# A change to a kernel

A Trainium2 kernel in raw Bass. Each change is traced through the code before it is run; then its result is given, and at the end why.

## The inputs

The reference program's inputs, by name, type and shape:

~~~text
x: float32 [8, 1024, 512]
cond_1024: float32 [8, 512]
L0_cond_Wqkv: float32 [512, 1536]
L0_cond_bqkv: float32 [1536]
L0_cond_Wproj: float32 [512, 512]
L0_cond_bproj: float32 [512]
L0_cond_W1: float32 [512, 2048]
L0_cond_b1: float32 [2048]
L0_cond_W2: float32 [2048, 512]
L0_cond_b2: float32 [512]
L0_cond_Wt: float32 [512, 3072]
L0_cond_bt: float32 [3072]
L0_cond_g1: float32 [512]
L0_cond_be1: float32 [512]
L0_cond_g2: float32 [512]
L0_cond_be2: float32 [512]
L1_cond_w_proj: float32 [1024, 512]
L1_cond_b_proj: float32 [1024]
L1_cond_rms_weight: float32 [512]
~~~

## The kernel

This version passes the check below. Parts that the changes do not touch are left out, as marked.

~~~python
import numpy as np
from contextlib import ExitStack
import concourse.bass as bass
from concourse import mybir
def build_block(nc, t, out):
    fp32 = mybir.dt.float32
    fp32r = mybir.dt.float32r
    ALU = mybir.AluOpType
    ACT = mybir.ActivationFunctionType
    AX = mybir.AxisListType
    B, L, D = t["x"].shape
    P = 128
    H, HD = 16, 32
# ... lines 14 to 17 left out
    NCH = L // CH
    TT = CH // P
    NG = H * HD // P
    GH = P // HD
    KT = L // P
    LN_EPS, RMS_EPS, Q_EPS = 1e-5, 1e-6, 1e-5
    SCALE = float(HD) ** -0.5
# ... lines 25 to 30 left out
    PARTS = 3 * HD
    ROWS = PARTS + 2
    NU = B * NG * NCH
    NGRP = B * NG
    PER_B = NG * NCH
    N_MAX = GH * TT * NCH
    ORDER = ("mgsamsmsmVVwmsmssmmsmVsmmmsssmVssmmsmssmsmsVss"
             "mmssVtDsr!psmVVnmmsmssmjsmjjjmssmjmmjsjjmmjjjsj")
    POOL_ORDER = "-1-3A-7Bl56"
    LAST = KT - 1
    LEAD = N_MAX - ORDER.split("!")[0].count("m")
    PV_LAG = 2
# ... lines 43 to 50 stand in the diff
    TR, SIDE, MM = (0, 1), 2, (3, 4, 5, 6, 7)
    SMAX, ST, PV_BANK, DEN_BANK = (0, 1, 2), (3, 4, 5), 6, 7
    ACC, TR2, UP = (0, 1, 2, 3), (4, 5), (6, 7)
    whole = ExitStack()
    with whole:
        def sem(name):
            return whole.enter_context(nc.semaphore(name))
        def sems(name, n):
# ... lines 59 to 79 left out
                for lo, hi in cuts:
                    if holes and holes[-1][1] == lo:
                        holes[-1][1] = hi
                    else:
                        holes.append([lo, hi])
        keep = Region()
        ident = keep("ident", [P, P])
        ones = keep("ones", [P, HD])
# ... lines 88 to 93 stand in the diff
        wqkv_hi = s1("wqkv_hi", [P, KD, 3 * D], fp32r)
        wqkv_lo = s1("wqkv_lo", [P, KD, 3 * D], fp32r)
        h_full = [s1(f"h_full{i}", [P, CH]) for i in range(2)]
        hT = [(s1(f"hT_hi{i}", [P, KD, CH], fp32r), s1(f"hT_lo{i}", [P, KD, CH], fp32r))
              for i in range(2)]
        qk_out = [s1(f"qk_out{i}", [P, 2, CH], fp32r) for i in range(3)]
        v_out = [s1(f"v_out{i}", [P, D]) for i in range(3)]
        bv = s1("bv", [P, D])
# ... lines 102 to 109 left out
        siluT = s0("siluT", [P, KD, HD])
# ... lines 111 to 131 left out
        k_stack = [early("k_stack0", [ROWS, GH, L], fp32r)]
        q_stack = [None, early("q_stack1", [ROWS, GH, CH], fp32r)]
        v_group = [early("v_group0", [P, KT, P])]
        q_stack[0] = early("q_stack0", [ROWS, GH, CH], fp32r)
        max_part = early("max_part", [P, N_MAX])
        max_q = early("max_q", [P, GH * TT])
        negmax_hi = early("negmax_hi", [GH * TT, P], fp32r)
        negmax_lo = early("negmax_lo", [GH * TT, P], fp32r)
        probs_own = [early("probs0", [P, GH, CH])]
# ... lines 141 to 145 left out
        k_stack.append(s2("k_stack1", [ROWS, GH, L], fp32r))
        q_stack.append(s2("q_stack2", [ROWS, GH, CH], fp32r))
        probs_own += [s2(f"probs{kt}", [P, GH, CH]) for kt in range(1, KT - ROTATING)]
        probs_round = [s2(f"probs_round{i}", [P, GH, CH]) for i in range(ROTATING)]
# ... lines 150 to 156 left out
        den_inv = project_region("den_inv", [P, CH // HD])
        weighted = [project_region(f"weighted{i}", [P, CH]) for i in range(2)]
        last = Region(top=True)
        gate1_bias = last("gate1_bias", [P, D])
        s2.close()
        early.close()
        s3 = Region()
        w_raw_region = Region(top=True)
        w_raw = [w_raw_region(f"w_raw{i}", [P, HB * D]) for i in range(3)]
        x1 = [last("x1_0", [P, TT, D])]
        xn_mlp = last("xn2", [P, TT, D])
        w1_hi, w1_lo, w2_hi, w2_lo = [], [], [], []
        def piece_buffers(count):
            for n in range(len(w1_hi), len(w1_hi) + count):
                w1_hi.append(s3(f"w1_hi{n}", [P, KD, HB * P], fp32r))
                w1_lo.append(s3(f"w1_lo{n}", [P, KD, HB * P], fp32r))
                w2_hi.append(s3(f"w2_hi{n}", [P, HB, D], fp32r))
                w2_lo.append(s3(f"w2_lo{n}", [P, HB, D], fp32r))
        piece_buffers(NPC // 2)
        h_hi = s3("h2_hi", [P, KD, CH], fp32r)
        h_lo = s3("h2_lo", [P, KD, CH], fp32r)
        g_full = [s3(f"g_full{i}", [P, CH]) for i in range(2)]
# ... lines 179 to 187 stand in the diff
        piece_buffers(NPC - NPC // 2)
        w_raw_region.close()
        x1.append(s3("x1_1", [P, TT, D]))
        y_out = [s3(f"y_out{i}", [P, D]) for i in range(2)]
        rms_eps = s3("rms_eps", [P, 1])
        rms_root = s3("rms_root", [P, TT + 1])
        psum = whole.enter_context(nc.psum_tensor("psum", [P, 8, 512], fp32))
        qk_dram = nc.dram_tensor("qk_parts", (B, 2, 2 * D, L), fp32, kind="Internal").ap()
# ... lines 196 to 210 left out
        act_wprojhi, dve_wprojlo = sem("act_wprojhi"), sem("dve_wprojlo")
        a_cond, a_vec, a_bv, a_wtg = sem("a_cond"), sem("a_vec"), sem("a_bv"), sem("a_wt_gate")
        a_wt, a_wraw, a_x = sems("a_wt", 3), sems("a_wraw", KD), sems("a_x", 2)
        a_qk, a_v = sems("a_qk", 3), sems("a_v", 3)
        a_rowb, a_rows, a_wp, a_cq, a_ob = (sem("a_row_bias"), sem("a_rows"), sem("a_wp"),
                                            sem("a_cq"), sem("a_out_bias"))
        a_wproj = sem("a_wproj")
        pe_smax, dve_smax, dve_gather = sem("pe_smax"), sem("dve_smax"), sem("dve_gather")
# ... lines 219 to 224 stand in the diff
        act_ahi, pool_alo, pe_proj2, dve_gated = (sem("act_ahi"), sem("pool_alo"),
                                                  sem("pe_proj2"), sem("dve_gated"))
        a_k, a_q, a_m, a_vg = sems("a_k", 2), sems("a_q", 3), sems("a_m", 3), sems("a_vg", 2)
        a_gated, a_g = sems("a_gated", 2), sems("a_g", 2)
        a_pair = {"A": sem("a_pair01"), "B": sem("a_pair23")}
        a_wr, act_w12, pool_w12 = sems("a_wr", 3), sem("act_w12"), sem("pool_w12")
        a_x1, a_g1b, a_r3, a_y = sems("a_x1", 2), sem("a_gate1_bias"), sem("a_rows3"), sems("a_y", 2)
        a_gr, pool_x1 = sem("a_gated_read"), sem("pool_x1")
        dve_norm2, act_sqrt2, dve_xn2 = sem("dve_norm2"), sem("act_sqrt2"), sem("dve_xn2")
# ... lines 234 to 255 left out
            return step - 8 if step < 13 else step - 14 if step >= 19 else None
        def piece_of(n):
            return (n + 1) * P > RAW
        def probs(u, kt):
            if kt < KT - ROTATING:
                return probs_own[kt]
            return probs_round[(u + kt) % ROTATING]
        POOL_STEPS = [(what, POOL_ORDER[i - 1:i] == "-") for i, what in enumerate(POOL_ORDER)
# ... lines 264 to 271 stand in the diff
            for name, at, n in (("bt", 0, 24), ("g1", 24, 4), ("be1", 28, 4), ("g2", 32, 4),
                                ("be2", 36, 4), ("bqkv", 40, 8), ("b1", 48, KM)):
                sp.dma_start(vec_rows[at:at + n, :],
                             t[name][0:n * P].rearrange("(n p) -> n p", p=P)).then_inc(a_vec, 16)
            wt_view = t["Wt"].rearrange("(k p) n -> p k n", p=P)
            sp.dma_start(wt[0][:, :, 0:D], wt_view[:, :, 0:D]).then_inc(a_wt[0], 16)
            sp.dma_start(wt[0][:, :, D:2 * D], wt_view[:, :, D:2 * D]).then_inc(a_wt[2], 16)
            for k in range(KD):
# ... lines 280 to 326 left out
        def sp_side(sp, k):
            if k in (2, 3):
# ... lines 329 to 332 left out
                for n, src in enumerate((t["bt"][bt_at:bt_at + D], t[bias][0:D])):
# ... lines 334 to 338 left out
            elif k == 5:
# ... lines 340 to 346 left out
                for n, src in enumerate((t["b_proj"][0:D], t["b_proj"][D:2 * D],
# ... lines 348 to 371 left out
        def load_keys(sp, G):
            b, g = divmod(G, NG)
            at = D + g * P
            for n, part in enumerate((0, 1, 0)):
                sp.dma_start(
                    k_stack[G % 2][n * HD:(n + 1) * HD, :, :].bitcast(fp32),
                    qk_dram[b, part, at:at + P, :].rearrange("(h d) t -> d h t", h=GH)
# ... lines 379 to 384 left out
        def load_q(sp, u):
            G, h = divmod(u, NCH)
            b, g = divmod(G, NG)
            for n, part in enumerate((0, 0, 1)):
                sp.dma_start(
                    q_stack[u % 3][n * HD:(n + 1) * HD, :, :].bitcast(fp32),
                    qk_dram[b, part, g * P:(g + 1) * P, h * CH:(h + 1) * CH]
                    .rearrange("(h d) t -> d h t", h=GH)).then_inc(a_q[u % 3], 16)
        def send_max(sp, u):
            sp.wait_ge(dve_neghi, u + 1)
            sp.wait_ge(dve_smax, ring_of_send(u) + 1)
            if u >= 3:
                sp.wait_ge(pe_st, (u - 2) * 32)
            for n, m in enumerate((negmax_hi, negmax_lo)):
# ... lines 399 to 404 left out
        def three_pass(pe, dst, terms, between=None):
            last = None
            for n, (lh, ll, rh, rl) in enumerate(terms):
# ... lines 408 to 411 left out
                last = pe.matmul(dst, ll, rh, start=False, stop=n == len(terms) - 1)
            return last
# ... lines 414 to 423 left out
        def pe_norm_rows(pe, half, n):
# ... lines 425 to 435 left out
            for k in range(KD):
                i = pe.matmul(psum[k * HD:(k + 1) * HD, bank, :], siluT[:, k, :],
# ... lines 438 to 505 left out
        def pe_maximum(pe, at):
            u, n = divmod(at.n, N_MAX)
            if u >= NU:
# ... lines 509 to 516 left out
            if at.turn >= 3:
                pe.wait_ge(dve_smax, at.turn - 2)
# ... lines 519 to 522 left out
        def pe_send_max(pe, at, u):
            pe.wait_ge(dve_smax, at.turn - 2)
            pe.wait_ge(dve_gather, u + 1)
            pe.transpose(psum[0:GH * TT, SMAX[at.turn % 3], 0:P], max_q[:, :],
                         ident[:, :]).then_inc(pe_smax, 1)
            at.turn += 1
        def pe_stage1(pe, at):
# ... lines 530 to 540 left out
            for c in range(NC):
                hi, lo = hT[c % 2]
                last = c == NC - 1
                for j in range(3 * KD):
# ... lines 545 to 553 left out
                    if last and j == 1:
# ... lines 555 to 560 left out
                    else:
                        if last and j == 2 * KD:
# ... lines 563 to 566 left out
                    if last and 1 <= j <= KD:
                        early()
                    if n >= len(MM):
                        three_pass(pe, psum[:, bank1(n), :], terms,
                                   early if last and j else None).then_inc(pe_proj1, 1)
                    if KD <= j < 2 * KD and not last:
# ... lines 573 to 592 left out
        def act_stage1(act):
# ... lines 594 to 605 left out
            for c in range(NC):
                last = c == NC - 1
                if last:
# ... lines 609 to 612 left out
                for j in range(2 * KD):
# ... lines 614 to 624 left out
                    if j >= KD and not last:
# ... lines 626 to 656 left out
        def dve_normalise(dve, c):
            x_tile = x_bufs[c % 2]
# ... lines 659 to 661 left out
            for i in range(TT):
                s = dve.bn_stats(stats[:, i, :], x_tile[:, i, :])
# ... lines 664 to 676 left out
            for i in range(TT):
                s = dve.tensor_scalar(xn[:, i, :], x_tile[:, i, :], moments[:, i, 0:1],
# ... lines 679 to 827 left out
        def dve_maximum(dve, at):
            u, n = divmod(at.n, N_MAX)
            if u >= NU:
# ... lines 831 to 835 left out
            dve.reduce_max(max_part[:, n:n + 1], psum[:, SMAX[at.turn % 3], :],
                           AX.X).then_inc(dve_smax, 1)
            at.turn += 1
            if n == N_MAX - 1:
                dve.wait_ge(dve_smax, at.turn)
# ... lines 841 to 845 left out
        def dve_send_max(dve, at, u):
# ... lines 847 to 850 left out
            dve.tensor_scalar(negmax_hi[:, :], psum[0:GH * TT, bank, 0:P], -1.0, None,
                              ALU.mult).then_inc(dve_neghi, 1)
            dve.wait_ge(dve_neghi, u + 1)
            dve.scalar_tensor_tensor(negmax_lo[:, :], psum[0:GH * TT, bank, 0:P], -1.0,
                                     negmax_hi[:, :].bitcast(fp32), ALU.mult,
                                     ALU.subtract).then_inc(dve_smax, 1)
            at.turn += 1
        def dve_stage1(dve, at):
            dve.wait_ge(pool_const, 2)
            dve.tensor_reduce(fold[:, :], ident[:, :].rearrange("p (k b) -> p b k", b=HD)[:, 0:B, :],
# ... lines 861 to 877 left out
            def early(count):
                for _ in range(count):
                    if at.n < N_MAX + LEAD:
                        dve_maximum(dve, at)
            for c in range(NC):
                last = c == NC - 1
                if last:
# ... lines 885 to 889 left out
                for j in range(2 * KD):
                    n = c * 2 * KD + j
                    if last and j:
# ... lines 893 to 903 left out
                    if j >= KD and not last:
# ... lines 905 to 907 left out
                if last:
                    dve_send_max(dve, at, 0)
                for i in range(TT):
                    n = c * TT + i
                    if last:
# ... lines 913 to 920 left out
        def pool_stage1(pool):
# ... lines 922 to 927 left out
            pool.memset(ones[:, :], 1.0).then_inc(pool_const, 1)
# ... lines 929 to 943 left out
        def sp_attention(sp):
# ... lines 945 to 949 left out
            for u in range(NU - 1):
# ... lines 951 to 957 left out
                if 0 < u and u + 2 < NU:
                    sp.wait_ge(pe_st, u * 32)
                    load_q(sp, u + 2)
                if u % PER_B == 2 and b:
                    if b >= 2:
                        sp.wait_ge(dve_gated, 8 * (b - 1))
                    load_gates(sp, b)
                values = 0
                for what in ORDER:
                    if what == "!":
                        send_max(sp, u + 1)
                        if u == NU - 2:
                            load_first_chunk(sp)
                    elif what == "V":
                        values += 1
                        if values == PV_LAG and half == 0 and G + 1 < NGRP:
# ... lines 974 to 981 left out
        def store_gated(sp, n):
            b, i = divmod(n, KT)
            sp.wait_ge(dve_gated, n + 1)
            sp.dma_start(gated_dram[b, i * P:(i + 1) * P, :],
                         gated[n % 2][:, :]).then_inc(a_gated[n % 2], 16)
        def pe_score(pe, u, kt, h):
            G = u // NCH
            n = (u * KT + kt) * GH + h
# ... lines 990 to 998 left out
        def pe_values(pe, u, kt):
            G = u // NCH
            pe.wait_ge(act_exp, (u * KT + kt + 1) * GH)
# ... lines 1002 to 1006 left out
                    pe.wait_ge(dve_evict1, NC * 12)
            for h in range(GH):
                i = pe.matmul(psum[h * HD:(h + 1) * HD, PV_BANK, :],
                              v_group[G % 2][:, kt, h * HD:(h + 1) * HD],
                              probs(u, kt)[:, h, :], start=kt == 0, stop=kt == LAST)
            i.then_inc(pe_pv, 1)
        def pe_denominators(pe, u):
            if u - PROJ_LAG >= 0:
# ... lines 1015 to 1024 stand in the diff
            if m == 0:
                pe.wait_ge(act_ahi, n + 1)
                pe.wait_ge(pool_alo, n + 1)
                if n == 0:
                    pe.wait_ge(dve_wprojlo, 1)
            k, kind = divmod(m, 3)
            left, right = ((hi, wproj_hi), (hi, wproj_lo), (lo, wproj_hi))[kind]
            i = pe.matmul(psum[:, bank, :], left[:, k, :], right[:, k, :], start=m == 0,
                          stop=m == 3 * KD - 1)
            if m == 3 * KD - 1:
                i.then_inc(pe_proj2, 1)
# ... lines 1036 to 1038 left out
        def pe_attention(pe, at):
            for u in range(NU - 1):
                scores, values, products = 0, 0, 0
                for what in ORDER:
                    if what == "s":
                        pe_score(pe, u, *divmod(scores, GH))
                        scores += 1
# ... lines 1046 to 1049 left out
                    elif what == "V":
                        if values >= PV_LAG:
                            pe_values(pe, u, values - PV_LAG)
                        elif u:
                            pe_values(pe, u - 1, values - PV_LAG + KT)
                        values += 1
                    elif what == "D" and u:
                        pe_denominators(pe, u - 1)
                    elif what == "j" and u - PROJ_LAG >= 0:
                        if products == 0:
                            pe.wait_ge(dve_attn, u)
                        pe_project_product(pe, u - PROJ_LAG, DEN_BANK, products)
                        products += 1
        def act_project(act, n):
            b, i = divmod(n, KT)
            if b < B - 1:
                act.wait_ge(dve_attn, PER_B * (b + 1))
            else:
                act.wait_ge(dve_attn, NU - 1 if i < KT // 2 else NU)
            if n >= 2:
                act.wait_ge(pe_proj2, n - 1)
            act.activation(attn_hi[n % 2][:, :, :], attn[b % 2][:, :, i * P:(i + 1) * P],
                           ACT.Copy).then_inc(act_ahi, 1)
        def act_weigh(act, u):
            act.wait_ge(pe_pv, KT * (u + 1))
            if u >= 2:
                act.wait_ge(dve_attn, u - 1)
# ... lines 1077 to 1087 left out
                    act.wait_ge(a_v[i], 16 * ((NC * 4 + 2 - i) // 3))
        def act_wait_for_buffer(act, u, kt):
            if kt >= KT - ROTATING:
                before = KT - ROTATING + (kt + 1) % ROTATING
                act.wait_ge(pe_pv, KT * (u - 1) + before + 1)
                if before == KT - ROTATING:
                    act.wait_ge(pe_den, u)
                else:
# ... lines 1096 to 1102 stand in the diff
        def act_exponential(act, u, kt, h):
            if h == 0 and u == 0:
                act_wait_for_stage1(act, kt)
            elif h == 0:
                act_wait_for_buffer(act, u, kt)
            n = (u * KT + kt) * GH + h
            act.wait_ge(pe_st, n + 1)
            act.activation(probs(u, kt)[:, h, :], psum[:, ST[n % 3], :],
                           ACT.Exp, scale=SCALE).then_inc(act_exp, 1)
        def act_attention(act):
            for u in range(NU - 1):
                tile = u - PROJ_LAG
                scores = 0
                for what in ORDER:
                    if what == "s":
                        act_exponential(act, u, *divmod(scores, GH))
                        scores += 1
                    elif what == "w" and u:
# ... lines 1121 to 1126 stand in the diff
            if u == 0:
                dve.wait_ge(pe_proj1, NC * 12)
                dve.wait_ge(dve_evict1, NC * 12)
                for i in range(3):
                    dve.wait_ge(a_qk[i], 16 * ((NC * 8 + 2 - i) // 3))
                    dve.wait_ge(a_v[i], 16 * ((NC * 4 + 2 - i) // 3))
            dve.wait_ge(pe_den, u + 1)
            if u:
                dve.wait_ge(dve_recip, u)
            dve.transpose(den_turned[:, :], psum[:, den_bank(u), :]).then_inc(dve_turned, 1)
        def dve_recip_columns(dve, u):
# ... lines 1138 to 1140 left out
            dve.reciprocal(den_inv[:, :], den_turned[:, :].rearrange("p (n q) -> p n q", q=HD)
                           [:, :, 0]).then_inc(dve_recip, 1)
        def dve_spread_columns(dve, u):
            dve.wait_ge(dve_recip, u + 1)
            dve.transpose(psum[:, den_bank(u), :].rearrange("p (n q) -> p n q", q=HD),
                          den_inv[:, :].unsqueeze(2).to_broadcast([P, CH // HD, HD])
                          ).then_inc(dve_spread, 1)
        def dve_normalise_attention(dve, u):
# ... lines 1149 to 1155 left out
            dve.tensor_tensor(attn[b % 2][:, g, half * CH:(half + 1) * CH], weighted[u % 2][:, :],
                              psum[:, den_bank(u), :], ALU.mult).then_inc(dve_attn, 1)
        def dve_gate(dve, n, bank):
            b = n // KT
            dve.wait_ge(pe_proj2, n + 1)
            if n % KT == 0:
                dve.wait_ge(a_g[b % 2], 16 * (b // 2 + 1))
            if n >= 2:
                dve.wait_ge(a_gated[n % 2], 16 * (n // 2))
            dve.tensor_tensor(gated[n % 2][:, :], psum[:, bank, :], gates[b % 2][:, :],
                              ALU.mult).then_inc(dve_gated, 1)
        def dve_attention(dve, at):
            for u in range(NU - 1):
                for what in ORDER:
# ... lines 1170 to 1173 left out
                    elif what == "g" and u - PROJ_LAG >= 1:
                        dve_gate(dve, u - PROJ_LAG - 1, DEN_BANK)
# ... lines 1176 to 1183 left out
        def pool_project(pool, n):
            b, i = divmod(n, KT)
            pool.wait_ge(act_ahi, n + 1)
            if n >= 2:
                pool.wait_ge(pe_proj2, n - 1)
            pool.tensor_tensor(attn_lo[n % 2][:, :, :], attn[b % 2][:, :, i * P:(i + 1) * P],
                               attn_hi[n % 2][:, :, :].bitcast(fp32),
                               ALU.subtract).then_inc(pool_alo, 1)
        def pool_pair(pool, u, which):
            of, to = PAIRS[which]
            pool.wait_ge(act_exp, (u * KT + to + 1) * GH)
            pool.wait_ge(pe_pv, KT * u + to + 1)
            pool.dma_start(out=probs(u, to)[:, :, :], in_=probs(u, of)[:, :, :],
                           accum_op=ALU.add).then_inc(a_pair[which], 16)
        def pool_add(pool, u, kt):
            total = probs(u, KT - ROTATING)
            first = kt == SUMS[0]
            if first:
                pool.wait_ge(act_exp, (u * KT + KT - ROTATING + 1) * GH)
                pool.wait_ge(pe_pv, KT * u + KT - ROTATING + 1)
            else:
                pool.wait_ge(pool_sum, sums_done(u, kt) - 1)
            if kt < KT - ROTATING:
                pool.wait_ge(a_pair["AB"[kt // 2]], 16 * (u + 1))
            else:
                pool.wait_ge(act_exp, (u * KT + kt + 1) * GH)
            pool.tensor_tensor(total[:, :, :], total[:, :, :], probs(u, kt)[:, :, :],
                               ALU.add).then_inc(pool_sum, 1)
        def pool_attention(pool):
# ... lines 1213 to 1221 left out
            pool.wait_ge(pool_ones, 2)
            for u in range(NU - 1):
                for what, before in POOL_STEPS:
                    v = u - before
                    if v < 0:
                        continue
                    if what in PAIRS:
                        pool_pair(pool, v, what)
# ... lines 1230 to 1235 stand in the diff
        def left_bank(n):
            return (SMAX[1], SMAX[2], DEN_BANK)[(n - LEFT[0]) % 3]
        def weight_view(m):
            n, which = divmod(m, 2)
            raw = w_raw[m % 3]
            at = n * HB
            if which == 0:
                return (raw[:, :].rearrange("p (a b) -> p a b", a=KD),
# ... lines 1244 to 1248 left out
        def load_weights(sp, m):
            view, src, _, _ = weight_view(m)
# ... lines 1251 to 1254 left out
        def act_weights(act, m):
            view, _, hi, _ = weight_view(m)
            act.wait_ge(a_wr[m % 3], 16 * (m // 3 + 1))
            act.activation(hi[:, :, :], view, ACT.Copy).then_inc(act_w12, 1)
        def pool_weights(pool, m):
            view, _, hi, lo = weight_view(m)
            pool.wait_ge(a_wr[m % 3], 16 * (m // 3 + 1))
            pool.wait_ge(act_w12, m + 1)
            pool.tensor_tensor(lo[:, :, :], view, hi[:, :, :].bitcast(fp32),
                               ALU.subtract).then_inc(pool_w12, 1)
        def load_x1(sp, c):
            b, half = divmod(c, NCH)
            sp.dma_start(x1[c % 2][:, :, :],
# ... lines 1268 to 1282 left out
        def load_first_chunk(sp):
            sp.wait_ge(pe_pv, KT * (NU - 2))
            sp.wait_ge(pe_st, 32 * (NU - 2))
            sp.wait_ge(pe_smax, ring_of_send(NU - 3) + 1)
            for i in range(2):
                sp.wait_ge(a_gated[i], 16 * (TT // 2))
            load_x1(sp, 0)
            load_gated(sp, 0)
            load_gate1_bias(sp, 0)
# ... lines 1292 to 1310 stand in the diff
            pe.wait_ge(act_exp, ((NU - 1) * KT + kt + 1) * GH)
            for h in range(GH):
                i = pe.matmul(psum[h * HD:(h + 1) * HD, den_bank(NU - 1), :], ones[:, :],
                              probs(NU - 1, kt)[:, h, :], start=kt == 0, stop=kt == LAST)
            if kt == LAST:
# ... lines 1316 to 1322 stand in the diff
                    scores += 1
                elif what == "V":
                    if values >= PV_LAG:
                        pe_values(pe, u, values - PV_LAG)
# ... lines 1327 to 1400 stand in the diff
        def pool_residual_part(pool, c, k):
            what, half = divmod(k, 2)
            at = slice(half * TT // 2, (half + 1) * TT // 2)
            o = x1[c % 2][:, at, :]
            if what == 0:
                pool.wait_ge(a_x1[c % 2], 16 * (c // 2 + 1))
                pool.wait_ge(a_g1b, 16 * (c // NCH + 1))
                pool.tensor_tensor(o, o,
                                   gate1_bias[:, :].unsqueeze(1).to_broadcast([P, TT // 2, D]),
                                   ALU.add).then_inc(pool_x1, 1)
            else:
                pool.wait_ge(a_gr, 16 * (c + 1))
# ... lines 1413 to 1439 stand in the diff
            return TAIL_SPLITS
        def sp_mlp(sp, done, loaded):
            for c in range(NC + 1):
                b, half = divmod(c, NCH)
                live = c < NC
                if live:
                    for i in range(KM):
                        if c == 0 and done < 2 * NPC:
# ... lines 1448 to 1481 left out
        def pe_transpose_h(pe, c, blocks):
            for f in blocks:
                n = c * KD + f
                if f == 0:
                    pe.wait_ge(dve_xn2, c + 1)
                if n >= 2:
                    pe.wait_ge(dve_full2, n - 1)
                elif n == 0:
                    pe.wait_ge(act_exp, NU * 32)
                for i in range(TT):
                    tr = pe.transpose(psum[:, TR2[n % 2], i * P:(i + 1) * P],
                                      xn_mlp[:, i, f * P:(f + 1) * P], ident[:, :])
                tr.then_inc(pe_tr2, 1)
        def pe_up_tile(pe, c, i):
# ... lines 1496 to 1503 left out
            elif n == 0:
                pe.wait_ge(act_weighted, NU)
                pe.wait_ge(dve_attn, NU)
            elif n == 1:
                pe.wait_ge(dve_gated, B * KT - 1)
# ... lines 1509 to 1513 left out
        def pe_down_tile(pe, c, i):
# ... lines 1515 to 1520 left out
            for m in range(TT):
                if i == 0:
                    if c:
                        pe.wait_ge(dve_y2, (c - 1) * TT + m + 1)
                    elif m == 0:
                        pe.wait_ge(dve_gated, B * KT)
# ... lines 1527 to 1553 left out
        def pe_mlp(pe):
            for c in range(NC):
                for n in range(2):
                    if c:
                        pe_transpose_h(pe, c, (2 * n, 2 * n + 1))
# ... lines 1559 to 1564 left out
        def act_sqrt_mlp(act, c):
            act.wait_ge(dve_norm2, 4 * (c + 1))
            act.activation(inv_std2[:, :], inv_std2[:, :], ACT.Sqrt).then_inc(act_sqrt2, 1)
        def act_transpose_h(act, c, blocks):
            for f in blocks:
                n = c * KD + f
                act.wait_ge(dve_full2, n + 1)
                if f == 0 and c:
                    act.wait_ge(pe_up, c * KM)
                act.activation(h_hi[:, f, :], work[f % 2][:, :], ACT.Copy).then_inc(act_h2, 1)
        def act_up_tile(act, c, i):
            n = c * KM + i
            bias = cols[:, B1 + i:B1 + i + 1]
            act.wait_ge(pe_up, n + 1)
            if n >= 2:
                act.wait_ge(dve_glo, n - 1)
            act.activation(g_full[n % 2][:, :], psum[:, UP[n % 2], :], ACT.Gelu,
                           bias=bias).then_inc(act_g, 1)
            if n >= 3:
                act.wait_ge(pe_down, (n - 2) * TT)
            act.activation(g_parts[n % 3][:, 0, :], psum[:, UP[n % 2], :], ACT.Gelu,
                           bias=bias).then_inc(act_ghi, 1)
        def act_finish(act, c):
            for n in range(TT):
# ... lines 1589 to 1593 left out
                act.activation(work[n % 2][:, :], x1[c % 2][:, n, :], ACT.Square,
# ... lines 1595 to 1597 left out
        def act_end(act):
# ... lines 1599 to 1601 left out
            for n in range(TT):
# ... lines 1603 to 1605 left out
                act.activation(g_full[n % 2][:, :], x1[(NC - 1) % 2][:, n, :], ACT.Square,
# ... lines 1607 to 1610 left out
        def act_mlp(act, done):
            for c in range(NC + 1):
                if 0 < c < NC:
                    act_transpose_h(act, c, range(KD))
                if c < NC:
                    for i in range(KM):
                        if c == 0 and done < 2 * NPC:
                            if done == NPC:
                                act.wait_ge(dve_gated, B * KT)
# ... lines 1620 to 1635 stand in the diff
                dve.wait_ge(dve_xn2, c)
            for i in range(TT):
                s = dve.bn_stats(stats2[:, i, :], x_tile[:, i, :])
            s.then_inc(dve_norm2, 1)
            dve.wait_ge(dve_norm2, 4 * c + 1)
            for i in range(TT):
                s = dve.bn_aggr(moments2[:, i, :], stats2[:, i, :])
            s.then_inc(dve_norm2, 1)
            dve.wait_ge(dve_norm2, 4 * c + 2)
            dve.tensor_scalar(inv_std2[:, :], moments2[:, :, 1], LN_EPS, None,
# ... lines 1646 to 1651 stand in the diff
            for i in range(TT):
                s = dve.tensor_scalar(xn_mlp[:, i, :], x_tile[:, i, :], moments2[:, i, 0:1],
                                      inv_std2[:, i:i + 1], ALU.subtract, ALU.mult)
            s.then_inc(dve_xn2, 1)
        def dve_transpose_h(dve, c, blocks):
            b = c // NCH
            for f in blocks:
                n = c * KD + f
                dve.wait_ge(pe_tr2, n + 1)
                if n == 0:
                    dve.wait_ge(side_free, 2)
                if f < 2:
                    if c >= 2:
                        dve.wait_ge(act_sq, (c - 1) * TT)
                else:
                    dve.wait_ge(dve_lo2, n - 1)
                    dve.wait_ge(act_h2, n - 1)
                dve.tensor_scalar(work[f % 2][:, :], psum[:, TR2[n % 2], :],
                                  ln_scale[:, 1, f, b:b + 1], ln_shift[:, 1, f, b:b + 1],
                                  ALU.mult, ALU.add).then_inc(dve_full2, 1)
            for f in blocks:
                if f == 0 and c:
                    dve.wait_ge(pe_up, c * KM)
                dve.wait_ge(act_h2, c * KD + f + 1)
                dve.tensor_tensor(h_lo[:, f, :], work[f % 2][:, :], h_hi[:, f, :].bitcast(fp32),
                                  ALU.subtract).then_inc(dve_lo2, 1)
# ... lines 1678 to 1685 left out
        def dve_finish_first(dve, c):
            for n in range(TT):
# ... lines 1688 to 1698 left out
                dve.tensor_tensor(x1[c % 2][:, n, :], x1[c % 2][:, n, :], work[n % 2][:, :],
# ... lines 1700 to 1706 left out
        def dve_finish_third(dve, c, n):
# ... lines 1708 to 1714 left out
            dve.scalar_tensor_tensor(y_out[k % 2][:, :], x1[c % 2][:, n, :],
                                     square_sum[:, n:n + 1], rows3[:, 2, :], ALU.mult,
                                     ALU.mult).then_inc(dve_out, 1)
        def dve_end_residual(dve, n):
            x_tile = x1[(NC - 1) % 2][:, n, :]
# ... lines 1720 to 1729 left out
            dve.tensor_tensor(x_tile, x_tile, work[n % 2][:, :], ALU.add).then_inc(dve_end_x, 1)
        def dve_end_scale(dve, n):
# ... lines 1732 to 1736 left out
            dve.scalar_tensor_tensor(xn_mlp[:, n, :], x1[(NC - 1) % 2][:, n, :],
# ... lines 1738 to 1746 left out
        def dve_mlp(dve):
            for c in range(NC + 1):
                if 0 < c < NC:
                    dve_transpose_h(dve, c, (0, 1))
                    dve_transpose_h(dve, c, (2, 3))
                if 0 < c < NC:
                    dve_finish_first(dve, c - 1)
                if c < NC:
                    for i in range(KM):
                        dve_up_tile(dve, c, i)
                        if c and i == 2:
                            dve_finish_second(dve, c - 1)
# ... lines 1759 to 1765 stand in the diff
            k = c * TT + n
            pool.wait_ge(dve_out, k + 1)
            y = y_out[k % 2]
            pool.tensor_tensor(y[:, :], y[:, :], rows3[:, 3, :], ALU.add).then_inc(pool_out, 1)
        def pool_mlp(pool, done):
            for c in range(NC + 1):
                if c < NC:
                    for i in range(KM):
                        if c == 0 and done < 2 * NPC:
                            if done == NPC:
                                pool.wait_ge(dve_gated, B * KT)
                                pool.wait_ge(pe_proj2, B * KT)
                                for k in range(2):
                                    pool.wait_ge(a_gated[k], 16 * (B * KT // 2))
                            pool_weights(pool, done)
# ... lines 1781 to 1787 left out
                        if i == 10:
                            pool.wait_ge(dve_xn2, c + 1)
                            pool.wait_ge(a_r3, 64 * (c // NCH + 1))
                            pool.tensor_tensor(
                                x1[c % 2][:, :, :], x1[c % 2][:, :, :],
# ... lines 1793 to 1801 left out
        def _(sp):
# ... lines 1803 to 1811 left out
        def _(act):
# ... lines 1813 to 1816 left out
        def _(dve):
# ... lines 1818 to 1823 left out
        def _(pool):
# ... lines 1825 to 1828 left out
        def _(pe):
# ... lines 1830 to 1851 left out
~~~

## The check

Each version is built for the chip and then run in the instruction-level simulator with its race detector on. The run must end, and the outputs must be finite and agree with the reference within bounds. A version can fail by a data race, a semaphore race, a deadlock, NaN or inf, wrong values, a read of memory that it has not written, or a refusal by the build. The simulator fills memory that was never written with NaN and refuses most reads of bytes that still belong to an earlier tile.

## Change 1, to the kernel above

~~~diff
--- before.py
+++ after.py
@@ -43,8 +43,7 @@
     ROTATING = 4
     PAIRS = {"A": (0, 1), "B": (2, 3)}
     PROJ_LAG = PER_B + 1
-    LAST_ORDER = ("sssVVsJsJsJsJs" "sssVdVdsJsJsJsJs" "sssVdVdsJsJsJsJs" "sssVdVdDsJsJsJsJs"
-                  "JJJJJJJJVdVd")
+    LAST_ORDER = ("sss" + "J" * 12 + "sVVee" + "sJsJsJsJVdD" + "sJsJsJsJVd" * 6 + "J" * 8 + "Vd")
     LEFT = list(range(NU - 1 - PROJ_LAG, B * KT))
     HB = 2
     NPC = KM // HB
@@ -88,6 +87,10 @@
         cols = keep("cols", [P, 64])
         ln_scale = keep("ln_scale", [P, 2, KD, B])
         ln_shift = keep("ln_shift", [P, 2, KD, B])
+        stats2 = keep("stats2", [P, TT, 6])
+        moments2 = keep("moments2", [P, TT, 2])
+        inv_std2 = keep("inv_std2", [P, TT])
+        gelu_probe = keep("gelu_probe", [P, 1])
         s1 = Region()
         x_bufs = [s1(f"x_in{i}", [P, TT, D]) for i in range(2)]
         xn = s1("xn", [P, TT, D])
@@ -179,9 +182,6 @@
         work = [s3(f"work{i}", [P, CH]) for i in range(2)]
         g_parts = [s3(f"g_parts{i}", [P, 2, CH], fp32r) for i in range(3)]
         rows3 = s3("rows3", [P, 4, D])
-        stats2 = s3("stats2", [P, TT, 6])
-        moments2 = s3("moments2", [P, TT, 2])
-        inv_std2 = s3("inv_std2", [P, TT])
         square_sum = s3("square_sum", [P, TT])
         wproj_region.close()
         project_region.close()
@@ -219,6 +219,7 @@
         dve_neghi = sem("dve_neghi")
         pe_st, act_exp, pe_pv, act_weighted = (sem("pe_st"), sem("act_exp"), sem("pe_pv"),
                                                sem("act_weighted"))
+        pe_merged = sem("pe_merged")
         pool_sum, pe_den, dve_turned, dve_recip, dve_spread, dve_attn = (
             sem("pool_sum"), sem("pe_den"), sem("dve_turned"), sem("dve_recip"),
             sem("dve_spread"), sem("dve_attn"))
@@ -264,8 +265,10 @@
                       if what != "-"]
         SUMS = ([int(w) for w, before in POOL_STEPS if w.isdigit() and not before]
                 + [int(w) for w, before in POOL_STEPS if w.isdigit() and before])
+        MERGED = [to for _, to in PAIRS.values()]
+        LAST_SUMS = [kt for kt in SUMS if kt not in MERGED]
         def sums_done(u, kt):
-            return len(SUMS) * u + SUMS.index(kt) + 1
+            return len(SUMS) * u + (LAST_SUMS if u == NU - 2 else SUMS).index(kt) + 1
         def sp_stage1(sp):
             sp.dma_start(cond[:, :], t["cond"]).then_inc(a_cond, 16)
             sp.dma_start(x_bufs[0][:, :, :], x_chunk(0)).then_inc(a_x[0], 16)
@@ -1015,10 +1018,10 @@
                 pe.wait_ge(dve_gated, u - PROJ_LAG + 1)
             elif u:
                 pe.wait_ge(dve_attn, u)
-            pe.wait_ge(pool_sum, len(SUMS) * (u + 1))
+            pe.wait_ge(pool_sum, sums_done(u, (LAST_SUMS if u == NU - 2 else SUMS)[-1]))
             for h in range(GH):
                 i = pe.matmul(psum[h * HD:(h + 1) * HD, DEN_BANK, :], ones[:, :],
-                              probs(u, KT - ROTATING)[:, h, :], start=True, stop=True)
+                              probs(u, KT - ROTATING)[:, h, :], start=u < NU - 2, stop=True)
             i.then_inc(pe_den, 1)
         def pe_project_product(pe, n, bank, m):
             hi, lo = attn_hi[n % 2], attn_lo[n % 2]
@@ -1096,7 +1099,9 @@
                     act.wait_ge(pool_sum, sums_done(u - 1, before))
             else:
                 act.wait_ge(pe_pv, KT * (u - 1) + kt + 1)
-                if kt % 2:
+                if kt % 2 and u == NU - 1:
+                    act.wait_ge(pe_merged, MERGED.index(kt) + 1)
+                elif kt % 2:
                     act.wait_ge(pool_sum, sums_done(u - 1, kt))
                 else:
                     act.wait_ge(a_pair["AB"[kt // 2]], 16 * u)
@@ -1121,6 +1126,8 @@
                         act_weigh(act, u - 1)
                     elif what == "a" and tile >= 0:
                         act_project(act, tile)
+                        if u == NU - 2:
+                            act_project(act, LEFT[0])
         def den_bank(u):
             return SMAX[0] if u == NU - 1 else DEN_BANK
         def dve_turn(dve, u):
@@ -1230,6 +1237,8 @@
                     elif what == "l":
                         if u - PROJ_LAG >= 0:
                             pool_project(pool, u - PROJ_LAG)
+                        if u == NU - 2:
+                            pool_project(pool, LEFT[0])
                     else:
                         pool_add(pool, v, int(what))
         ALL_MAXIMA = ring_of_send(NU - 1) + 1
@@ -1292,19 +1301,28 @@
             for m in range(3):
                 load_weights(sp, m)
         def sp_tail(sp):
-            for tile in range(LEFT[0] - 1, LEFT[2]):
+            for tile in range(LEFT[0] - 1, LEFT[4]):
                 store_gated(sp, tile)
             sp.wait_ge(pe_den, NU)
             sp.wait_ge(act_weighted, NU)
-            sp.wait_ge(pe_proj2, LEFT[2])
+            sp.wait_ge(pe_proj2, LEFT[4])
             load_rows3(sp, 0)
             loaded = 3
-            for n, tile in enumerate(LEFT[2:], 2):
+            for n, tile in enumerate(LEFT[4:], 4):
                 store_gated(sp, tile)
-                if n in (4, 5, 7, 8, 9):
+                if n in (4, 5, 7, 9):
                     load_weights(sp, loaded)
                     loaded += 1
             return TAIL_SPLITS, loaded
+        def pe_merged_denominators(pe, n):
+            u = NU - 2
+            if n == 0:
+                pe.wait_ge(dve_gated, LEFT[0])
+            pe.wait_ge(a_pair["AB"[n]], 16 * (u + 1))
+            for h in range(GH):
+                i = pe.matmul(psum[h * HD:(h + 1) * HD, DEN_BANK, :], ones[:, :],
+                              probs(u, MERGED[n])[:, h, :], start=n == 0, stop=False)
+            i.then_inc(pe_merged, 1)
         def pe_last_denominators(pe, kt):
             if kt == 0:
                 pe.wait_ge(dve_smax, ALL_MAXIMA)
@@ -1316,7 +1334,7 @@
                 i.then_inc(pe_den, 1)
         def pe_tail(pe):
             u = NU - 1
-            scores, values, dens, products = 0, 0, 0, 0
+            scores, values, merged, dens, products = 0, 0, 0, 0, 0
             for what in LAST_ORDER:
                 if what == "s":
                     pe_score(pe, u, *divmod(scores, GH))
@@ -1327,74 +1345,89 @@
                     else:
                         pe_values(pe, u - 1, values - PV_LAG + KT)
                     values += 1
+                elif what == "e":
+                    pe_merged_denominators(pe, merged)
+                    merged += 1
                 elif what == "D":
                     pe_denominators(pe, u - 1)
                 elif what == "d":
                     pe_last_denominators(pe, dens)
                     dens += 1
                 elif what == "J":
-                    if products == 0:
-                        pe.wait_ge(dve_smax, ALL_MAXIMA)
                     n, m = divmod(products, 3 * KD)
+                    if m == 0:
+                        pe_wait_left_bank(pe, n)
                     pe_project_product(pe, LEFT[n], left_bank(LEFT[n]), m)
                     products += 1
-            for n, tile in enumerate(LEFT[2:], 2):
-                if n == 2:
-                    pe.wait_ge(dve_attn, NU - 1)
-                else:
-                    pe.wait_ge(dve_gated, tile - 2)
+            for n, tile in enumerate(LEFT[4:], 4):
+                pe_wait_left_bank(pe, n)
                 pe_project(pe, tile, left_bank(tile))
-                if n in (7, 8):
-                    pe_transpose_h(pe, 0, (2 * n - 14, 2 * n - 13))
+                if n in (5, 7):
+                    pe_transpose_h(pe, 0, (n - 5, n - 4))
+        def pe_wait_left_bank(pe, n):
+            if n < 2:
+                pe.wait_ge(dve_smax, ALL_MAXIMA)
+            elif n == 2:
+                pe.wait_ge(dve_attn, NU - 1)
+            else:
+                pe.wait_ge(dve_gated, LEFT[n - 3] + 1)
         def act_tail(act):
             u = NU - 1
-            act_project(act, LEFT[0])
             scores, values = 0, 0
             for what in LAST_ORDER:
                 if what == "s":
                     act_exponential(act, u, *divmod(scores, GH))
                     scores += 1
-                    if scores == 16:
-                        act_project(act, LEFT[1])
+                    if scores in (3, 14, 24, 32):
+                        act_project(act, LEFT[1 + (3, 14, 24, 32).index(scores)])
                 elif what == "V":
                     values += 1
                     if values == PV_LAG:
                         act_weigh(act, u - 1)
-            act_project(act, LEFT[2])
-            act_project(act, LEFT[3])
+            act_project(act, LEFT[5])
+            act_sqrt_mlp(act, 0)
+            act.wait_ge(act_sqrt2, 1)
+            act.activation(gelu_probe[:, :], inv_std2[:, 0:1], ACT.Gelu)
             act_weigh(act, u)
-            for n in (4, 5):
-                act_project(act, LEFT[n])
-            act_sqrt_mlp(act, 0)
             act.wait_ge(pe_den, NU)
             act.wait_ge(dve_gated, LEFT[2])
             act_weights(act, 0)
+            act_weights(act, 1)
             act_project(act, LEFT[6])
-            act_weights(act, 1)
+            act_weights(act, 2)
             act_project(act, LEFT[7])
-            act_weights(act, 2)
+            act_transpose_h(act, 0, (0, 1))
             act_project(act, LEFT[8])
-            act_transpose_h(act, 0, (0, 1))
             act_project(act, LEFT[9])
             act_transpose_h(act, 0, (2, 3))
             for m in range(3, TAIL_SPLITS):
                 act_weights(act, m)
             return TAIL_SPLITS
         def dve_tail(dve):
-            u = NU - 1
-            dve_gate(dve, LEFT[0] - 1, DEN_BANK)
-            dve_gate(dve, LEFT[0], left_bank(LEFT[0]))
-            for v, n in ((u - 1, 1), (u, 2)):
+            def normalise(v):
                 dve_turn(dve, v)
                 dve_recip_columns(dve, v)
                 dve_spread_columns(dve, v)
                 dve_normalise_attention(dve, v)
+            def gate(n):
                 dve_gate(dve, LEFT[n], left_bank(LEFT[n]))
-            dve_normalise_mlp(dve, 0)
-            for n, tile in enumerate(LEFT[3:], 3):
-                dve_gate(dve, tile, left_bank(tile))
-                if n in (7, 8):
-                    dve_transpose_h(dve, 0, (2 * n - 14, 2 * n - 13))
+            dve_gate(dve, LEFT[0] - 1, DEN_BANK)
+            gate(0)
+            normalise(NU - 2)
+            gate(1)
+            gate(2)
+            dve_moments_mlp(dve, 0)
+            gate(3)
+            normalise(NU - 1)
+            dve_rows_mlp(dve, 0)
+            gate(4)
+            gate(5)
+            dve_transpose_h(dve, 0, (0, 1))
+            gate(6)
+            gate(7)
+            dve_transpose_h(dve, 0, (2, 3))
+            gate(8)
+            gate(9)
         def pool_residual(pool, c):
             for k in range(4):
                 pool_residual_part(pool, c, k)
@@ -1413,27 +1446,22 @@
                 pool.wait_ge(pool_x1, 4 * c + half + 1)
                 pool.tensor_tensor(o, o, xn_mlp[:, at, :], ALU.add).then_inc(pool_x1, 1)
         def pool_tail(pool):
-            pool_project(pool, LEFT[0])
+            pool_project(pool, LEFT[1])
             for what, before in POOL_STEPS:
-                if before:
+                if before and int(what) not in MERGED:
                     pool_add(pool, NU - 2, int(what))
-            pool_project(pool, LEFT[1])
             pool_residual_part(pool, 0, 0)
             pool_residual_part(pool, 0, 1)
             pool_project(pool, LEFT[2])
             pool_residual_part(pool, 0, 2)
-            pool_project(pool, LEFT[3])
             pool_residual_part(pool, 0, 3)
-            for n in (4, 5):
+            for n in (3, 4, 5):
                 pool_project(pool, LEFT[n])
             pool.wait_ge(pe_den, NU)
             pool.wait_ge(act_weighted, NU)
-            pool_weights(pool, 0)
-            pool_project(pool, LEFT[6])
-            pool_weights(pool, 1)
-            for n in (7, 8):
-                pool_project(pool, LEFT[n])
-            pool_weights(pool, 2)
+            for m in range(3):
+                pool_weights(pool, m)
+                pool_project(pool, LEFT[6 + m])
             pool_project(pool, LEFT[9])
             for m in range(3, TAIL_SPLITS):
                 pool_weights(pool, m)
@@ -1620,16 +1648,18 @@
                                 act.wait_ge(pe_proj2, B * KT)
                                 for k in range(2):
                                     act.wait_ge(a_gated[k], 16 * (B * KT // 2))
+                            act_up_tile(act, c, i)
                             act_weights(act, done)
                             done += 1
-                        act_up_tile(act, c, i)
+                        else:
+                            act_up_tile(act, c, i)
                         if c and i == 2:
                             act_finish(act, c - 1)
                         if i == 13 and c + 1 < NC:
                             act_sqrt_mlp(act, c + 1)
                 else:
                     act_end(act)
-        def dve_normalise_mlp(dve, c):
+        def dve_moments_mlp(dve, c):
             x_tile = x1[c % 2]
             dve.wait_ge(pool_x1, 4 * (c + 1))
             if c:
@@ -1646,6 +1676,8 @@
                               ALU.add).then_inc(dve_norm2, 1)
             dve.wait_ge(dve_norm2, 4 * c + 3)
             dve.reciprocal(inv_std2[:, :], inv_std2[:, :]).then_inc(dve_norm2, 1)
+        def dve_rows_mlp(dve, c):
+            x_tile = x1[c % 2]
             dve.wait_ge(act_sqrt2, c + 1)
             if c:
                 dve.wait_ge(pe_tr2, c * KD)
@@ -1759,7 +1791,8 @@
                         if c and 3 <= i < 3 + TT:
                             dve_finish_third(dve, c - 1, i - 3)
                         if i == 13 and c + 1 < NC:
-                            dve_normalise_mlp(dve, c + 1)
+                            dve_moments_mlp(dve, c + 1)
+                            dve_rows_mlp(dve, c + 1)
                 else:
                     dve_end(dve)
         def pool_finish_third(pool, c, n):
~~~

### Trace

**Step 1. Hunks in order.**
- `LAST_ORDER` is rewritten, with a new letter `e`.
- `stats2`, `moments2`, `inv_std2` move from `s3` to `keep`, joined by a new `gelu_probe`.
- New semaphore `pe_merged`, lists `MERGED` and `LAST_SUMS`, and a changed `sums_done`.
- `pe_denominators` changes its wait and uses `start=u < NU - 2`.
- `act_wait_for_buffer` waits on `pe_merged` for odd kt < 4 of the last unit.
- ACT and Pool project `LEFT[0]` inside unit NU-2.
- `sp_tail` stores through LEFT[3] before its waits and preloads 4 weights instead of 5.
- New `pe_merged_denominators` and `pe_wait_left_bank`.
- All five tails are reordered.
- `act_mlp` puts the up tile before the weight split.
- `dve_normalise_mlp` splits into moments and rows.

**Step 2. Counts.** `ORDER` holds 32 `s` and GH=4, so KT=8, NCH=2, PER_B=8, PROJ_LAG=9. LEFT is NU-10..NU-1, ten tiles. New `LAST_ORDER`: s = 3+1+4+24 = 32; J = 12+4+24+8 = 48, four tiles of 12; V = 2+1+6+1 = 10 (two for NU-2, eight for NU-1); d = 1+6+1 = 8; e = 2; D = 1. The remaining loop starts at LEFT[4], which matches.

**Step 3. Pool sums.** `"-1-3A-7Bl56"` gives 1, 3, 7 as "before" steps, so SUMS = [5,6,1,3,7] and LAST_SUMS = [5,6,7]. Unit NU-2 adds 5 and 6 in the loop (5(NU-2)+1, +2); the tail adds only 7 (+3). `pe_denominators` waits for sums_done(NU-2,7) = 5(NU-2)+3, which is reached. For smaller u it is 5u+5, as before. Could `sums_done` be called with kt 1 or 3 for NU-2? `act_wait_for_buffer` at u=NU-1 asks before = 5, 6, 7 for kt 4, 5, 6, `pe_den` for kt 7, and odd kt < 4 goes to `pe_merged`. The tail skips 1 and 3 by `int(what) not in MERGED`. No ValueError.

**Step 4. Denominator of NU-2.** `e` 0 multiplies probs 1 (0+1 after pair A), `e` 1 probs 3 (2+3), D adds probs 4 (4+5+6+7). Every kt enters once. Bits: `start=n == 0` clears bank 7 in each of four 32-partition quadrants, one per h; the later matmuls have start False. Does anything write bank 7 between? From `e` to D there are scores (3,4,5), J of LEFT[1] (bank 2), V (bank 6), d (bank 0). Nothing does. Per the Trainium skill's PSUM page, a matmul without first_mm adds where the bit is set, so the sum holds.

**Step 5. Bank 7 before `e`.** Tile LEFT[0]-1 was projected there. `e` 0 waits `dve_gated, LEFT[0]`, met by DVE's first tail gate. That gate needs only `pe_proj2` from unit NU-2 and an old store. Ordered.

**Step 6. Overwriting probs.** ACT kt=0 and 2 of NU-1 wait for `a_pair` 16(NU-1) and the PV. kt=1 waits `pe_merged` 1, kt=3 waits 2. The increment hangs on the fourth matmul; the TensorE page states that matmuls complete in program order. `e` itself waits for the pair DMA's full count, so the accumulated bytes have landed.

**Step 7. `LEFT[0]` early.** At u=NU-2 ACT waits dve_attn NU-8 and pe_proj2 ≥ NU-11, meaning tile NU-12, finished in PE's unit NU-3. attn_hi and attn_lo of that parity are then free. Pool follows through `act_ahi`. PE's first 12 J after three scores wait on `dve_smax`, `act_ahi` and `pool_alo`, all produced in unit NU-2 without tail work. No cycle.

**Step 8. Middle of the tail.** LEFT[1]: ACT projects after 3 exponentials, needing tile LEFT[0]-1 only; Pool projects first in its tail. ACT exponential kt=1 needs `pe_merged` 1, and PE reaches `e` after score 3 and two values of NU-2. D needs Pool's add 7. ACT after 14 exponentials waits dve_attn NU-1: D comes after PE score 7, before that. LEFT[2] starts in repeat 3 after score 16, which needs exponential 13, already issued by ACT. LEFT[3] starts in repeat 6; ACT projects it after 24, needing tile LEFT[1], done in repeat 2. Pool's residual parts before LEFT[3] need DMAs started in unit NU-2.

**Step 9. Left banks.** LEFT[0..9] use 1,2,7,1,2,7,1,2,7,1. n<2 waits for all maxima, n=2 waits dve_attn NU-1 (the normalisation of NU-2 has left bank 7), n≥3 waits for the gate of n-3. Each reuse is covered. Bank 0 belongs only to unit NU-1's denominators.

**Step 10. End of ACT and DVE tails.** ACT: LEFT[4] needs tile LEFT[2]; LEFT[5] needs tile LEFT[3], whose eight J precede the last V. Sqrt waits `dve_norm2` 4; moments follow gate 2 and need `pool_x1` 4, given before Pool's LEFT[3]. ACT weighs NU-1 after that, and DVE normalises NU-1 later than moments, so there is no loop. DVE's transpose (0,1) waits for ACT's h_hi after LEFT[7], which needs tile LEFT[5], already done at gate 5. Transpose (2,3) waits for ACT after LEFT[9], which needs tile LEFT[7], gated before. PE's transpose (0,1) uses banks 4,5 after `act_exp, NU * 32`.

**Step 11. SP.** Store LEFT[3] follows gate 3; the waits for pe_den NU and act_weighted NU need no later store. Gate 6 needs store LEFT[4], which comes after `load_rows3`. The in-between loads presumably free a raw buffer through weight 0, 1 or 2; Pool's order w0, p6, w1, p7, w2 supplies these before the matching gates. The guard in `load_weights`, TAIL_SPLITS and the loop of `sp_mlp` are left out; nothing printed shows that seven preloads instead of eight breaks them.

**Step 12. `act_mlp`.** At c=0, up tile i needs weight index at most i; TAIL_SPLITS+i are already split, at least 3+i. The down tile three behind, needed by `g_parts`, also has its weights. No cycle.

**Step 13. Moved buffers.** Moments now run while unit NU-1 is live, so s3 storage would have overlapped; `keep` removes that. `inv_std2` is written by DVE, rooted by ACT, and read by the probe after `act_sqrt2` 1. The next write, chunk 1 moments, follows DVE waits on later ACT work, and the ScalarE queue is strict FIFO. The probe's operands are [P,1] fp32 SBUF, legal, and its output is never read. The four tensors hold 148 bytes of data a partition; the total of `keep` cannot be formed.

**Step 14. `work` earlier.** `dve_transpose_h` (0,1) now runs after gate 5, but still after the normalisation of NU-1, so scores, values, exponentials and denominators are complete. `side_free` is incremented in unseen lines; no printed tail raises it, so the move leaves its source alone. `xn_mlp` is rewritten after `pool_x1` 4, when Pool has read the gated rows.

**Step 15. Weighing.** No printed line yields a fault. The riskiest access is ACT's write of probs 1 and 3 for the last unit, closed by `act.wait_ge(pe_merged, MERGED.index(kt) + 1)`; next is the split group in bank 7, closed by the `dve_gated` wait and by the other banks' separation. Residual risk lies in space and the unseen weight loader. The forecast is a pass.

Verdict before the run: it passes the check (chance of passing: 80 in 100).

### Result

The version passed the check. It also gave the right result on a Trainium2 chip.

## Why change 1 passed

A near version failed with a data race:

~~~text
RaceCondition: Single-core race (core 0)
READ(q_stack0_104) without proper synchronization with prior op WRITE(stats2_142) which is DVE instruction #3185, but this READ is only synchronized with DVE instructions through #3182.
Prior Instruction I-16881 : DVE BNStats wait:S[pool_x1]>=4 out=[dt.float32@stats2_142_set:[[24, 128], [1, 6]]] in=[dt.float32@x1_0_140_set:[[2048, 128], [1, 512]]] 
[cut]
~~~

From that version to this one:

~~~diff
--- before.py
+++ after.py
@@ -88,4 +88,8 @@
         ln_scale = keep("ln_scale", [P, 2, KD, B])
         ln_shift = keep("ln_shift", [P, 2, KD, B])
+        stats2 = keep("stats2", [P, TT, 6])
+        moments2 = keep("moments2", [P, TT, 2])
+        inv_std2 = keep("inv_std2", [P, TT])
+        gelu_probe = keep("gelu_probe", [P, 1])
         s1 = Region()
         x_bufs = [s1(f"x_in{i}", [P, TT, D]) for i in range(2)]
@@ -165,8 +169,4 @@
         x1 = [last("x1_0", [P, TT, D])]
         xn_mlp = last("xn2", [P, TT, D])
-        stats2 = last("stats2", [P, TT, 6])
-        moments2 = last("moments2", [P, TT, 2])
-        inv_std2 = last("inv_std2", [P, TT])
-        gelu_probe = last("gelu_probe", [P, 1])
         w1_hi, w1_lo, w2_hi, w2_lo = [], [], [], []
         def piece_buffers(count):
~~~

The change pulls the chunk-0 MLP statistics forward. `dve_moments_mlp(dve, 0)` runs after `gate(2)` and before `normalise(NU - 1)`, so `bn_stats` writes `stats2` while unit NU-1 is still being scored. It waits for `pool_x1`, which shows that `x1` is ready. It waits for nothing that says `q_stack0` has been read for the last time.

The statistics therefore need bytes that no attention buffer has used, or whose last use is ordered before this write. The lines `stats2 = keep("stats2", [P, TT, 6])` and the three after it supply them.

The near version differs only there: it took them from `last`, the region of `x1_0` and `xn2`. Its message names that collision: the DVE BNStats writing `stats2`, with `wait:S[pool_x1]>=4`, against a READ of `q_stack0` synchronized with DVE only through #3182, while the write is #3185. The reader's id is cut; likely it is a score matmul on PE.

The deciding rule comes from the message and the code: reused bytes need an ordered path between the last use and the next. In the kernel before the change, `dve_normalise_mlp` followed the last unit's normalisation, which waits for `pe_den`, so the statistics could share attention bytes. The early `gelu_probe` write by ACT, before `act_weigh(act, u)`, gets the same protection from `keep`.

The trace in hindsight. The forecast was right. Step 13 decided it: it says the moments run while unit NU-1 is live and that `keep` removes the overlap. The recount gives 96 + 32 + 16 + 4 = 148 bytes of data. Its remark that `s3` storage would have overlapped is not run; the near run shows the collision for `last`. The 32 `s`, 48 `J`, 10 `V`, 8 `d` and the wait for 5(NU-2)+3 recount correctly. Step 11 rested on the left-out `load_weights` and `sp_mlp`, with "presumably", and step 14 on unseen `side_free` lines. The pass settles the open space doubt and shows that seven preloaded weights work with the hidden loader in the simulator; the chip run also gave the right result.

To carry over. When work is moved ahead of the end of a phase, check for each buffer it writes, small scratch included, whether its region reuses bytes that phase still reads, and whether any wait before the write covers those reads.
